# A change to a kernel

A Trainium2 kernel in raw Bass. Each change is traced through the code before it is run; then its result is given, and at the end why.

## The inputs

From the reference program:

~~~python
kernel_name = 'mk_macaron_d1_jaxref_r8_b7d470'
_drawn_inputs = setup_inputs
def setup_inputs(seed: int=0):
    np.random.seed(seed)
    _w = jnp.asarray
    def _L0_attn_setup():
        import jax, jax.numpy as jnp
        import numpy as np
        B, T, C = (4, 512, 128)
        H = 16
        D = C // H
        W_SCALE = 0.02
        key = jax.random.key(seed)
        ks = jax.random.split(key, 9)
        inp = {'x': jax.random.normal(ks[0], (B, T, C), dtype=jnp.float32)}
        for i, nm in enumerate(['q', 'k', 'v', 'o']):
            inp[f'W{nm}'] = jax.random.normal(ks[1 + i], (C, C), dtype=jnp.float32) * W_SCALE
            inp[f'b{nm}'] = jnp.zeros((C,), dtype=jnp.float32)
        return inp
    _L0_attn_in = _L0_attn_setup()
    def _L0_ffn_setup():
        import jax, jax.numpy as jnp
        import numpy as np
        E = 8
        K = 2
        CAP_FACTOR = 1.0
        key = jax.random.key(seed)
        k0, k1, k2, k3 = jax.random.split(key, 4)
        B, S, M, H = (4, 256, 128, 512)
        x = jax.random.normal(k0, (B, S, M), jnp.float32)
        wg = jax.random.normal(k1, (M, E), jnp.float32) * 0.02
        w1 = jax.random.normal(k2, (E, M, H), jnp.float32) * 0.02
        b1 = jnp.zeros((E, H), jnp.float32)
        w2 = jax.random.normal(k3, (E, H, M), jnp.float32) * 0.02
        b2 = jnp.zeros((E, M), jnp.float32)
        return {'x': x, 'wg': wg, 'w1': w1, 'b1': b1, 'w2': w2, 'b2': b2}
    _L0_ffn_in = _L0_ffn_setup()
    _d = {'L0_attn_x': _L0_attn_in['x'], 'L0_attn_Wq': _L0_attn_in['Wq'], 'L0_attn_bq': _L0_attn_in['bq'], 'L0_attn_Wk': _L0_attn_in['Wk'], 'L0_attn_bk': _L0_attn_in['bk'], 'L0_attn_Wv': _L0_attn_in['Wv'], 'L0_attn_bv': _L0_attn_in['bv'], 'L0_attn_Wo': _L0_attn_in['Wo'], 'L0_attn_bo': _L0_attn_in['bo'], 'L0_ffn_wg': _L0_ffn_in['wg'], 'L0_ffn_w1': _L0_ffn_in['w1'], 'L0_ffn_b1': _L0_ffn_in['b1'], 'L0_ffn_w2': _L0_ffn_in['w2'], 'L0_ffn_b2': _L0_ffn_in['b2']}
    _x0 = _d['L0_attn_x']
    _d['L0_attn_x'] = jax.random.normal(jax.random.fold_in(jax.random.key(seed), 1), (8, 512, 128), dtype=_x0.dtype)
    del _x0
    return _d
def setup_inputs(seed=0):
    import zlib
    import numpy as np
    out = dict(_drawn_inputs(seed))
    spreads = {'L0_attn_bq': (0.0, 2.0),
     'L0_attn_bk': (0.0, 2.0),
     'L0_attn_bv': (0.0, 0.369),
     'L0_attn_bo': (0.0, 0.1),
     'L0_ffn_b1': (0.0, 0.381),
     'L0_ffn_b2': (0.0, 0.1)}
    factors = {'L0_attn_Wq': 37.826, 'L0_attn_Wk': 23.844, 'L0_attn_Wv': 8.0}
    for name, (base, spread) in spreads.items():
        noise = np.random.default_rng([zlib.crc32(name.encode()), seed]).standard_normal(out[name].shape)
        drawn = base * np.exp(spread * noise) if base else spread * noise
        out[name] = jnp.asarray(drawn.astype(out[name].dtype))
    for name, factor in factors.items():
        out[name] = (out[name] * factor).astype(out[name].dtype)
    return out
~~~

## The kernel

This version passes the check below. Parts that the changes do not touch are left out, as marked.

~~~python
import concourse.bass as bass
from concourse import mybir
from contextlib import ExitStack
F32 = mybir.dt.float32
F32R = mybir.dt.float32r
BF16 = mybir.dt.bfloat16
I32 = mybir.dt.int32
ALU = mybir.AluOpType
ACT = mybir.ActivationFunctionType
AX = mybir.AxisListType.X
P = 128
NB, SEQ, C = 8, 512, 128
N = NB * SEQ
NT = N // P
GT = SEQ // P
NG = NT // GT
E, K, H = 8, 2, 512
HC = H // P
CAP = K * N // E
NCH = CAP // P
NSB = E * CAP // 512
HEADS, HD = 16, 8
EPS = 1e-5
FAR = -3e38
RSQRT_SEED = 1597463007.0
class Chain:
    def __init__(self, eng, sem):
        self.eng, self.sem, self.n, self.turns = eng, sem, 0, 0
    def add(self, ins):
        ins.then_inc(self.sem, 1)
        self.n += 1
    def wait(self):
        self.eng.wait_ge(self.sem, self.turns + self.n)
    def then(self, ins):
        self.add(ins)
        self.wait()
    def enter(self, i, count):
        self.start, self.count, self.turns = self.n, count, i * count
    def leave(self, turns):
        assert self.n - self.start == self.count, (self.n - self.start, self.count)
        self.n, self.turns = self.start + turns * self.count, 0
def macaron(nc, x_in, Wq, bq, Wk, bk, Wv, bv, Wo, bo, wg, w1, b1, w2, b2, out):
    ctx = ExitStack()
    with ctx:
        def sb(name, shape, dt=F32):
            return ctx.enter_context(nc.sbuf_tensor(name, shape, dt))
        def scoped(stage, name, shape, dt=F32):
            return stage.enter_context(nc.sbuf_tensor(name, shape, dt))
        def sem(name):
            return ctx.enter_context(nc.semaphore(name))
        def sems(name, n):
            return [sem(f"{name}{i}") for i in range(n)]
        xf = x_in.rearrange("b s c -> (b s) c")
        of = out.rearrange("b s c -> (b s) c")
        xn_dram = nc.dram_tensor("xn_dram", (N, C), F32, kind="Internal").ap()
        y_dram = nc.dram_tensor("y_dram", (E * CAP, C), F32, kind="Internal").ap()
        def rows(dram, at, tiles=GT):
            return dram[bass.ds(at, tiles * P), :].rearrange("(t p) c -> p t c", p=P)
        ident = sb("ident", [P, P])
        tri = sb("tri", [P, P], BF16)
        ones_bf = sb("ones_bf", [P, P], BF16)
        iota_lo = sb("iota_lo", [P, P])
        prefer = sb("prefer", [P, E])
        iota_hi = sb("iota_hi", [P, NCH])
        expert_base = sb("expert_base", [P, E])
        token_id = sb("token_id", [P, NT])
        carry = sb("carry", [P, E, K * NT])
        head_mask = sb("head_mask", [P, HEADS])
        block_mask = sb("block_mask", [P, P])
        ones_row = sb("ones_row", [2, P])
        ones2 = sb("ones2", [2, P], F32R)
        part01 = sb("part01", [2, 2])
        wg_sb = sb("wg_sb", [P, E])
        WT = sb("WT", [P, 4, C])
        bcol = sb("bcol", [P, E * HC + E + 1])
        nbq = sb("nbq", [P, 1])
        brow = sb("brow", [2, 3, C])
        bhi = sb("bhi", [2, 3, C], F32R)
        blo = sb("blo", [2, 3, C], F32R)
        bsum = sb("bsum", [2, 3, C])
        bpair = sb("bpair", [2, 3, C], F32R)
        wres = sb("wres", [P, E, 4, H], F32R)
        wst = [sb(f"wst{i}", [P, 4, H], F32R) for i in range(2)]
        x_sb = sb("x_sb", [P, NT, C])
        stats = sb("stats", [P, NT, 6])
        mean = sb("mean", [P, NT])
        nw = sb("nw", [P, 5, NT])
        rstd = sb("rstd", [P, NT])
        nmr = sb("nmr", [P, NT])
        gate = sb("gate", [P, K, NT])
        slot = sb("slot", [P, K, NT], I32)
        gidx = sb("gidx", [P, E * NCH], I32)
        bank = [ctx.enter_context(nc.psum_tensor(f"bank{i}", [P, 512], F32)) for i in range(8)]
        consts = sem("consts")
        const_chain = sem("const_chain")
        small_in = sems("small_in", 3)
        x_arrived = sems("x_arrived", 2)
        stats_done = sems("stats_done", 2)
        exp_raw_in = sems("exp_raw_in", 2)
        exp_hi = sem("exp_hi")
        exp_lo = sem("exp_lo")
        WT_ps = sem("WT_ps")
        WT_sb = sem("WT_sb")
        bpair_done = sem("bpair_done")
        dve_step = sem("dve_step")
        act_step = sem("act_step")
        rstd_done = sem("rstd_done")
        norm_dve = sem("norm_dve")
        norm_act = sem("norm_act")
        turned = sems("turned", 2)
        xnT_out = sems("xnT_out", 2)
        logits_done = sems("logits_done", 2)
        xn_stored = sems("xn_stored", 2)
        gap_done = sem("gap_done")
        exp_gap = sem("exp_gap")
        onehot_done = sem("onehot_done")
        counts_done = sem("counts_done")
        lo_ready = sem("lo_ready")
        lo_used = sem("lo_used")
        inverse_done = sem("inverse_done")
        gathered = sems("gathered", 4)
        w_loaded = sems("w_loaded", 2)
        xT_ready = sem("xT_ready")
        xh_ready = sem("xh_ready")
        xl_ready = sem("xl_ready")
        h_ready = sems("h_ready", HC)
        hf_ready = sems("hf_ready", HC)
        hh_ready = sems("hh_ready", HC)
        hl_ready = sems("hl_ready", HC)
        up_done = sem("up_done")
        yT_ready = sem("yT_ready")
        ytr_ready = sem("ytr_ready")
        y_ready = sem("y_ready")
# ... lines 134 to 149 left out
            ch.then(dve.tensor_scalar(y.bitcast(I32), v.bitcast(I32), -0.5, RSQRT_SEED, ALU.mult, ALU.add))
            for turn in range(3):
                ch.then(dve.tensor_tensor(a, y, y, ALU.mult))
                ch.then(dve.tensor_tensor(a, a, half, ALU.mult))
                ch.then(dve.scalar_tensor_tensor(out_ap if turn == 2 else y, a, 1.5, y, ALU.add, ALU.mult))
            ch.then(dve.scalar_tensor_tensor(nmr_ap, mean_ap, -1.0, out_ap, ALU.mult, ALU.mult))
        NBIAS = E * HC + E + 1
        class Route:
            def __init__(self, f, stage):
                self.f = f
                new = lambda name, shape, dt=F32: scoped(stage, f"{name}_{f}", shape, dt)
                self.L = new("logits", [P, NT, E])
                self.w = new("ranked", [P, NT, E])
                self.m = new("first", [P, NT])
                self.m2 = new("second", [P, NT])
                self.top = new("top", [P, NT])
                self.gap = new("gap", [P, NT])
                self.e2 = new("exp_gap_sb", [P, NT])
                self.choice = new("choice", [P, E, K, NT], BF16)
                self.pos = new("pos", [P, E, K * NT])
                self.cum = new("cum", [P, E, K * NT])
                self.base = new("base", [P, K * NT])
                self.at = new("at", [P, K * NT])
                self.at_i = new("at_i", [P, K * NT], I32)
                self.valid = new("valid", [P, K * NT])
                self.slotf = new("slotf", [P, K * NT])
                self.lof = new("lof", [P, K * NT])
                self.hif = new("hif", [P, K * NT])
                self.hi_oh = new("hi_oh", [P, K * NT, NCH])
                self.hi_tok = new("hi_tok", [P, K * NT, E * NCH], F32R)
                self.lo = new("lo", [P, 8, P], F32R)
                self.xns = new("xns", [P, 2, GT, C])
                self.xnT = new("xnT", [P, 2, SEQ])
            def sync(self, sp):
                f = self.f
                with sp.Fori(0, NG // 2) as i:
                    for u in range(2):
                        g = 2 * i + u
                        sp.wait_ge(norm_dve, NG * f + g + 1)
                        sp.wait_ge(norm_act, NG * f + g + 1)
                        sp.dma_start(rows(xn_dram, g * SEQ), self.xns[:, u]).then_inc(xn_stored[u], 16)
                for e in range(2):
                    if f == 0:
                        sp.wait_ge(exp_lo, e + 1)
                    sp.dma_start(wst[e][:].bitcast(F32), wres[:, e].bitcast(F32)).then_inc(w_loaded[e], 16)
                for u in range(2):
                    sp.wait_ge(xn_stored[u], 16 * NG // 2 * (f + 1))
                    sp.wait_ge(w_loaded[u], 16 * (E // 2 * f + 1))
            def scalar(self, act):
                f = self.f
                act.wait_ge(rstd_done, f + 1)
                with act.Fori(0, NG // 2) as i:
                    for u in range(2):
                        g = 2 * i + u
                        act.wait_ge(xn_stored[u], 16 * (NG // 2 * f + i))
                        act.wait_ge(turned[u], NG // 2 * f + i)
                        act.wait_ge(rstd_done, f + 1)
                        t = GT * g + GT - 1
                        nc.scalar.activation(self.xns[:, u, GT - 1], x_sb[:, bass.ds(t, 1), :].rearrange("p a c -> p (a c)"), ACT.Identity,
                                             bias=nmr[:, bass.ds(t, 1)], scale=rstd[:, bass.ds(t, 1)]).then_inc(norm_act, 1)
                    for u in range(2):
                        act.wait_ge(turned[u], NG // 2 * f + i + 1)
                        act.wait_ge(logits_done[u], NG // 2 * f + i)
                        nc.scalar.copy(self.xnT[:, u], bank[u][:]).then_inc(xnT_out[u], 1)
                act.wait_ge(gap_done, f + 1)
                nc.scalar.activation(self.e2[:], self.gap[:], ACT.Exp).then_inc(exp_gap, 1)
            def tensor(self, pe):
                f = self.f
                with pe.Fori(0, NG // 2) as i:
                    for u in range(2):
                        g = 2 * i + u
                        pe.wait_ge(norm_dve, NG * f + g + 1)
                        pe.wait_ge(norm_act, NG * f + g + 1)
                        pe.wait_ge(xnT_out[u], NG // 2 * f + i)
                        for t in range(GT):
                            last = nc.tensor.transpose(bank[u][:, t * P:(t + 1) * P], self.xns[:, u, t], ident[:])
                        last.then_inc(turned[u], 1)
                    for u in range(2):
                        g = 2 * i + u
                        pe.wait_ge(xnT_out[u], NG // 2 * f + i + 1)
                        for t in range(GT):
                            last = nc.tensor.matmul(bank[2][:, bass.ds((GT * g + t) * E, E)], self.xnT[:, u, t * P:(t + 1) * P],
                                                    wg_sb[:], start=True, stop=True)
                        last.then_inc(logits_done[u], 1)
                pe.wait_ge(onehot_done, f + 1)
                flat = self.choice[:].rearrange("p e k t -> p (e k t)")
                nc.tensor.matmul(bank[3][:], tri[:], flat, start=True, stop=True)
                nc.tensor.matmul(bank[4][:], ones_bf[:], flat, start=True, stop=True).then_inc(counts_done, 1)
                for j in range(K * NT):
                    pe.wait_ge(lo_ready, K * NT * f + j + 1)
                    nc.tensor.matmul(bank[5][:, 0:E * NCH], self.lo[:, j % 8], self.hi_tok[:, j],
                                     start=(j == 0), stop=(j == K * NT - 1)).then_inc(lo_used, 1)
            def vector(self, dve, ch):
                f = self.f
                layer_norm_scalars(ch, dve, stats, mean[:], rstd[:], nmr[:], [nw[:, q] for q in range(4)])
                dve.tensor_copy(nw[:, 4, 0:1], nmr[:, 0:1]).then_inc(rstd_done, 1)
                with dve.Fori(0, NG // 2) as i:
                    for u in range(2):
                        g = 2 * i + u
                        dve.wait_ge(xn_stored[u], 16 * (NG // 2 * f + i))
                        dve.wait_ge(turned[u], NG // 2 * f + i)
                        for tt in range(GT - 1):
                            t = GT * g + tt
                            last = dve.tensor_scalar(self.xns[:, u, tt], x_sb[:, bass.ds(t, 1), :].rearrange("p a c -> p (a c)"),
                                                     mean[:, bass.ds(t, 1)], rstd[:, bass.ds(t, 1)], ALU.subtract, ALU.mult)
                        last.then_inc(norm_dve, 1)
                for u in range(2):
# ... lines 257 to 311 left out
                gf = lambda k: gate[:, k]
                ch.then(dve.tensor_scalar(self.top[:], e2[:], 1.0, None, ALU.add))
                ch.then(dve.reciprocal(gap[:], self.top[:]))
                vk = lambda k: self.valid[:, k * NT:(k + 1) * NT]
                ch.add(dve.scalar_tensor_tensor(gf(0), gap[:], 0.5, vk(0), ALU.mult, ALU.mult))
                ch.then(dve.tensor_tensor(e2[:], e2[:], gap[:], ALU.mult))
                ch.then(dve.scalar_tensor_tensor(gf(1), e2[:], 0.5, vk(1), ALU.mult, ALU.mult))
                dve.wait_ge(lo_used, K * NT * (f + 1))
                ch.then(dve.tensor_copy(gidx[:], bank[5][:, 0:E * NCH]))
        class Experts:
            def __init__(self, f, stage):
                self.f, self.b = f, NSB * f
                new = lambda name, shape, dt=F32: scoped(stage, f"{name}_{f}", shape, dt)
                self.xg = new("xg", [P, 4, GT, C])
                self.xh = new("xh", [P, 2, 512], F32R)
                self.xl = new("xl", [P, 2, 512], F32R)
                self.hf = new("hf", [P, HC, 512])
                self.hh = new("hh", [P, 2, HC, 512], F32R)
                self.hl = new("hl", [P, 2, HC, 512], F32R)
                self.yT = new("yT", [P, 512])
                self.y_sb = new("y_sb", [P, 2, GT, C])
            def schedule(self, eng, step, warm=2):
                step(0, 0)
                step(0, 1)
                with eng.Fori(0, 3) as i:
                    for r in range(2, 6):
                        step(i, r)
                for r in range(2, 6):
                    step(3, r)
            @staticmethod
            def has(i, r, d):
                if isinstance(i, int):
                    return 0 <= 4 * i + r - d < NSB
                return True
            def sync(self, sp):
                def step(i, r):
                    s = 4 * i + r
                    if self.has(i, r, 2):
                        sp.wait_ge(y_ready, self.b + s - 1)
                        sp.dma_start(rows(y_dram, (s - 2) * 512), self.y_sb[:, r % 2]).then_inc(y_stored[r % 2], 16)
                    if r % 2 == 0 and not (isinstance(i, int) and (s < 2 or s + 2 >= NSB)):
                        slot_ = (r // 2 + 1) % 2
                        sp.wait_ge(hl_free, self.b + s)
                        sp.dma_start(wst[slot_][:].bitcast(F32), wres[:, bass.ds(2 * i + r // 2 + 1, 1)].rearrange("p a w n -> p (a w) n").bitcast(F32)).then_inc(w_loaded[slot_], 16)
                self.schedule(sp, step)
                for u in range(2):
                    sp.wait_ge(y_stored[u], 16 * NSB // 2 * (self.f + 1))
            def gpsimd(self, gp):
                for s in range(NSB):
                    S = self.b + s
                    if S >= 4:
                        gp.wait_ge(xT_ready, S - 3)
                    for t in range(GT):
                        j = GT * s + t
                        gp.indirect_dma_start(out=self.xg[:, s % 4, t], out_offset=None, in_=xn_dram,
                                              in_offset=bass.IndirectOffsetOnAxis(ap=gidx[:, j:j + 1], axis=0)).then_inc(gathered[s % 4], 16)
            def tensor(self, pe):
                f, b = self.f, self.b
                def turn(i, r):
                    pe.wait_ge(gathered[r % 4], 64 * (4 * f + i + r // 4 + 1))
                    pe.wait_ge(xl_ready, b + 4 * i + r)
                    for t in range(GT):
                        last = nc.tensor.transpose(bank[0][:, t * P:(t + 1) * P], self.xg[:, r % 4, t], ident[:])
                    last.then_inc(xT_ready, 1)
                def up(i, r, c):
                    w = wst[(r // 2) % 2]
                    s = 4 * i + r
                    if c == 0:
                        pe.wait_ge(xl_ready, b + s + 1)
                        pe.wait_ge(w_loaded[(r // 2) % 2], 16 * (4 * f + i + r // 4 + 1))
                    pe.wait_ge(hf_ready[c], b + s)
                    at = slice(c * P, (c + 1) * P)
                    nc.tensor.matmul(bank[1 + c][:], w[:, 0, at], self.xh[:, r % 2], start=True, stop=False)
                    nc.tensor.matmul(bank[1 + c][:], w[:, 0, at], self.xl[:, r % 2], start=False, stop=False)
                    nc.tensor.matmul(bank[1 + c][:], w[:, 2, at], self.xh[:, r % 2], start=False, stop=True).then_inc(h_ready[c], 1)
                def down(i, r, c):
                    w = wst[(r // 2) % 2]
                    s = 4 * i + r
                    pe.wait_ge(hl_ready[c], b + s + 1)
                    if c == 0:
                        pe.wait_ge(yT_ready, b + s)
                    at = slice(c * P, (c + 1) * P)
                    nc.tensor.matmul(bank[5][:], w[:, 1, at], self.hh[:, r % 2, c], start=(c == 0), stop=False)
                    nc.tensor.matmul(bank[5][:], w[:, 1, at], self.hl[:, r % 2, c], start=False, stop=False)
                    last = nc.tensor.matmul(bank[5][:], w[:, 3, at], self.hh[:, r % 2, c], start=False, stop=(c == HC - 1))
                    if c == HC - 1:
                        last.then_inc(hl_free, 1)
                def back(i, r):
                    s = 4 * i + r
                    pe.wait_ge(yT_ready, b + s + 1)
                    pe.wait_ge(y_ready, b + s)
                    for t in range(GT):
                        last = nc.tensor.transpose(bank[6][:, t * P:(t + 1) * P], self.yT[:, t * P:(t + 1) * P], ident[:])
                    last.then_inc(ytr_ready, 1)
                def step(i, r):
                    for c in range(HC):
                        if self.has(i, r, 0):
                            up(i, r, c)
                        if c == 0 and self.has(i, r, 2):
                            back(i, r - 2)
                        if self.has(i, r, 1):
                            down(i, r - 1, c)
                        if c == 0 and self.has(i, r, -1):
                            turn(i, r + 1)
                turn(0, 0)
                self.schedule(pe, step)
            def scalar(self, act):
                f, b = self.f, self.b
                def high(i, r):
                    act.wait_ge(xT_ready, b + 4 * i + r + 1)
                    nc.scalar.copy(self.xh[:, r % 2], bank[0][:]).then_inc(xh_ready, 1)
                def step(i, r):
                    s = 4 * i + r
                    if self.has(i, r, 2):
                        act.wait_ge(hl_free, b + s - 1)
                        act.wait_ge(ytr_ready, b + s - 2)
                        e = 2 * i + (r - 2) // 2
                        act.wait_ge(WT_sb, 2)
                        nc.scalar.activation(self.yT[:], bank[5][:], ACT.Identity,
                                             bias=bcol[:, bass.ds(E * HC + e, 1)]).then_inc(yT_ready, 1)
                    for c in range(HC):
                        if self.has(i, r, 0):
                            act.wait_ge(h_ready[c], b + s + 1)
                            act.wait_ge(hl_ready[c], b + s)
                            e = 2 * i + r // 2
                            bias = bcol[:, bass.ds(HC * e + c, 1)]
                            act.wait_ge(WT_sb, 2)
                            one = nc.scalar.activation(self.hf[:, c], bank[1 + c][:], ACT.Relu, bias=bias)
                            if c == HC - 1:
                                one = nc.scalar.activation(self.hh[:, r % 2, c], bank[1 + c][:], ACT.Relu, bias=bias)
                            one.then_inc(hf_ready[c], 1)
                        if c == 0 and self.has(i, r, -1):
                            high(i, r + 1)
                high(0, 0)
                self.schedule(act, step)
            def vector(self, dve):
                f, b = self.f, self.b
                def low(i, r):
                    dve.wait_ge(xh_ready, b + 4 * i + r + 1)
                    dve.tensor_tensor(self.xl[:, r % 2], bank[0][:], self.xh[:, r % 2].bitcast(F32), ALU.subtract).then_inc(xl_ready, 1)
                def step(i, r):
                    s = 4 * i + r
                    here = self.has(i, r, 0)
                    def h_high(c):
                        dve.wait_ge(hf_ready[c], b + s + 1)
                        dve.tensor_copy(self.hh[:, r % 2, c], self.hf[:, c]).then_inc(hh_ready[c], 1)
                    def h_low(c):
                        if c < HC - 1:
                            dve.wait_ge(hh_ready[c], b + s + 1)
                        else:
                            dve.wait_ge(hf_ready[c], b + s + 1)
                        dve.tensor_tensor(self.hl[:, r % 2, c], self.hf[:, c], self.hh[:, r % 2, c].bitcast(F32), ALU.subtract).then_inc(hl_ready[c], 1)
                    if here:
                        h_high(0)
                    if self.has(i, r, 2):
                        u = r % 2
                        dve.wait_ge(ytr_ready, b + s - 1)
                        dve.wait_ge(y_stored[u], 16 * (8 * f + 2 * i + (r - 2) // 2))
                        dve.tensor_copy(self.y_sb[:, u].rearrange("p t c -> p (t c)"), bank[6][:]).then_inc(y_ready, 1)
                    if here:
                        h_low(0)
                    if self.has(i, r, -1):
                        low(i, r + 1)
                    if here:
                        h_high(1)
                        h_high(2) if False else None
                        h_low(1)
                        h_high(2)
                        h_low(2)
                        h_low(3)
                low(0, 0)
# ... lines 483 to 504 left out
        class Attention:
# ... lines 506 to 526 left out
            def gather(self, gp):
                f = self.f
                for n in range(NG):
                    u = n % 2
                    if f * NG + n >= 2:
                        gp.wait_ge(yg_used[u], (NG * f + n) // 2)
                    for k in range(K):
                        for t in range(GT):
                            gp.indirect_dma_start(out=self.yg[:, u, k, t], out_offset=None, in_=y_dram,
                                                  in_offset=bass.IndirectOffsetOnAxis(ap=slot[:, k, GT * n + t:GT * n + t + 1], axis=0)).then_inc(yg_in[u], 16)
            def tensor(self, pe):
                def turn(u, n, i):
                    pe.wait_ge(a_norm, n + 1)
                    pe.wait_ge(a_anT, n)
                    for t in range(GT):
                        last = nc.tensor.transpose(bank[0][:, t * P:(t + 1) * P], self.an[:, u, t], ident[:])
                    last.then_inc(a_turned, 1)
# ... lines 544 to 556 left out
                def keysum(u, n, i):
                    pe.wait_ge(a_kk, n + 1)
                    pe.wait_ge(ones_col, 1)
                    pe.wait_ge(a_vact, n + 1)
                    pe.wait_ge(a_kvs, n)
                    for t in range(GT):
                        last = nc.tensor.matmul(bank[4][:, 0:C + 1], self.kk[:, u, t], self.vv[:, u, t], start=(t == 0), stop=(t == GT - 1))
                    last.then_inc(a_kv, 1)
                def query(u, n, i):
                    pe.wait_ge(a_kvs, n + 1)
                    pe.wait_ge(a_qT, n + 1)
                    pe.wait_ge(a_at, n)
                    for t in range(GT):
                        at = slice(t * P, (t + 1) * P)
                        nc.tensor.matmul(bank[5][:, at], self.qT[:, u, at], self.kv[:, u, 0:C], start=True, stop=True)
                        last = nc.tensor.matmul(bank[6][:, t * HEADS:(t + 1) * HEADS], self.qT[:, u, at],
                                                self.kv[:, u, C:C + HEADS], start=True, stop=True)
                    last.then_inc(a_num, 1)
                def turn_out(u, n, i):
                    pe.wait_ge(a_at, n + 1)
                    pe.wait_ge(a_atT, n)
                    for t in range(GT):
                        last = nc.tensor.transpose(bank[7][:, t * P:(t + 1) * P], self.an[:, u, t], ident[:])
                    last.then_inc(a_att, 1)
                def project(u, n, i):
                    pe.wait_ge(a_atT, n + 1)
                    pe.wait_ge(a_x2, n)
                    pe.wait_ge(a_qact, 2 * i + 2)
                    for t in range(GT):
                        at = slice(t * P, (t + 1) * P)
                        nc.tensor.matmul(bank[1][:, at], self.atT[:, u, at], WT[:, 3], start=True, stop=False)
                        last = nc.tensor.matmul(bank[1][:, at], ones2[:], bpair[:, 2], start=False, stop=True)
                    last.then_inc(a_o, 1)
# ... lines 590 to 593 left out
            def scalar(self, act, ch):
                def norm(u, n, i):
                    act.wait_ge(a_x1, i + 1)
                    for t in range(GT):
                        q = GT * u + t
                        last = nc.scalar.activation(self.an[:, u, t], self.x1[:, u, t], ACT.Identity,
                                                    bias=self.rsa[:, 1, q:q + 1], scale=self.rsa[:, 0, q:q + 1])
                    last.then_inc(a_norm, 1)
                def anT_out(u, n, i):
                    act.wait_ge(a_turned, n + 1)
                    nc.scalar.copy(self.anT[:, u], bank[0][:]).then_inc(a_anT, 1)
                def q_act(u, n, i):
                    act.wait_ge(a_q, n + 1)
                    bias = bcol[:, NBIAS - 1:NBIAS]
                    ch.add(nc.scalar.activation(self.ex[:, u], bank[1][:], ACT.Relu, bias=nbq[:], scale=-1.0))
                    nc.scalar.activation(self.re_[:, u], bank[1][:], ACT.Relu, bias=bias)
                    ch.wait()
                    nc.scalar.activation(self.ex[:, u], self.ex[:, u], ACT.Exp, scale=-1.0).then_inc(a_qact, 1)
                def k_act(u, n, i):
                    act.wait_ge(a_k, n + 1)
                    act.wait_ge(a_qT, n + 1)
                    ch.add(nc.scalar.activation(self.ex[:, u], bank[2][:], ACT.Relu, scale=-1.0))
                    nc.scalar.activation(self.re_[:, u], bank[2][:], ACT.Relu)
                    ch.wait()
                    nc.scalar.activation(self.ex[:, u], self.ex[:, u], ACT.Exp, scale=-1.0).then_inc(a_kact, 1)
                    nc.scalar.copy(self.vv[:, u, :, 0:C], bank[3][:].rearrange("p (t c) -> p t c", c=C)).then_inc(a_vact, 1)
                def atT_out(u, n, i):
                    act.wait_ge(a_att, n + 1)
                    nc.scalar.copy(self.atT[:, u], bank[7][:]).then_inc(a_atT, 1)
                with act.Fori(0, NG // 2) as i:
                    ch.enter(i, 4)
                    for part in (norm, anT_out, q_act, k_act, atT_out):
                        for u in range(2):
                            part(u, 2 * i + u, i)
                ch.leave(NG // 2)
            def front(self, dve, ch, i):
                for u in range(2):
                    n = 2 * i + u
                    dve.wait_ge(yg_in[u], 128 * (i + 1))
                    for t in range(GT):
                        tt = GT * n + t
                        xt = x_sb[:, bass.ds(tt, 1), :].rearrange("p a c -> p (a c)")
                        ch.add(dve.scalar_tensor_tensor(self.x1[:, u, t], self.yg[:, u, 0, t], gate[:, 0, bass.ds(tt, 1)], xt, ALU.mult, ALU.add))
                    ch.wait()
                    for t in range(GT):
                        tt = GT * n + t
                        ch.add(dve.scalar_tensor_tensor(self.x1[:, u, t], self.yg[:, u, 1, t], gate[:, 1, bass.ds(tt, 1)], self.x1[:, u, t], ALU.mult, ALU.add))
                    dve.tensor_copy(self.nwa[:, 4, 0:1], self.yg[:, u, 1, GT - 1, 0:1]).then_inc(yg_used[u], 1)
                ch.wait()
# ... lines 643 to 648 left out
            FRONT = 16 + 8 + 7 + 3 + 9 + 1
            def vector(self, dve, ch):
                def q_sum(u, n, i):
                    dve.wait_ge(a_qact, n + 1)
                    dve.tensor_tensor(self.qT[:, u], self.ex[:, u], self.re_[:, u], ALU.add).then_inc(a_qT, 1)
                def k_sum(u, n, i):
                    dve.wait_ge(a_kact, n + 1)
                    dve.tensor_tensor(self.kk[:, u].rearrange("p t c -> p (t c)"), self.ex[:, u], self.re_[:, u], ALU.add).then_inc(a_kk, 1)
                def kv_mask(u, n, i):
                    dve.wait_ge(a_kv, n + 1)
                    ch.add(dve.tensor_tensor(self.kv[:, u, 0:C], bank[4][:, 0:C], block_mask[:], ALU.mult))
                    ch.add(dve.tensor_tensor(self.kv[:, u, C:C + HEADS], head_mask[:], bank[4][:, C:C + 1].to_broadcast([P, HEADS]), ALU.mult))
                    ch.wait()
                    dve.tensor_copy(self.nwa[:, 4, 1:2], self.kv[:, u, 0:1]).then_inc(a_kvs, 1)
                def divide(u, n, i):
                    dve.wait_ge(a_num, n + 1)
                    ch.then(dve.tensor_scalar(self.den[:, u], bank[6][:, 0:GT * HEADS].rearrange("p (t h) -> p t h", h=HEADS), 1e-6, None, ALU.max))
                    ch.then(dve.reciprocal(self.den[:, u], self.den[:, u]))
                    dve.tensor_tensor(self.an[:, u].rearrange("p t (h d) -> p (t h) d", d=HD), bank[5][:].rearrange("p (a d) -> p a d", d=HD),
                                      self.den[:, u].rearrange("p t h -> p (t h)").unsqueeze(2).to_broadcast([P, GT * HEADS, HD]), ALU.mult).then_inc(a_at, 1)
                def residual(u, n, i):
                    dve.wait_ge(a_o, n + 1)
                    ch.add(dve.tensor_tensor(x_sb[:, bass.ds(GT * n, GT), :], bank[1][:].rearrange("p (t c) -> p t c", c=C), self.x1[:, u], ALU.add))
                    ch.wait()
                    dve.tensor_copy(self.nwa[:, 4, 2:3], self.x1[:, u, 0, 0:1]).then_inc(a_x2, 1)
                    for t in range(GT):
                        at = bass.ds(GT * n + t, 1)
                        ch.add(dve.bn_stats(stats[:, at].rearrange("p a s -> p (a s)"), x_sb[:, at].rearrange("p a c -> p (a c)")))
                with dve.Fori(0, NG // 2) as i:
# ... lines 678 to 685 left out
        def dve_chain(dve):
            if chain[0] is None:
                chain[0] = Chain(dve, dve_step)
            chain[0].eng = dve
            return chain[0]
        with ExitStack() as stage, nc.Block() as block:
            route = Route(0, stage)
            wexp_raw = scoped(stage, "wexp_raw", [P, 2, 2, H])
            wraw = scoped(stage, "wraw", [P, 4, C])
            brows = scoped(stage, "brows", [NBIAS, P])
            @block.sync
            def _(sp):
                with sp.Fori(0, NG // 2) as i:
                    for u in range(2):
                        sp.wait_ge(x_arrived[u], 16 * i)
                        sp.dma_start(x_sb[:, bass.ds((2 * i + u) * GT, GT), :], rows(xf, (2 * i + u) * SEQ)).then_inc(x_arrived[u], 16)
                with sp.Fori(0, E // 2) as i:
                    for u in range(2):
                        e = 2 * i + u
                        sp.wait_ge(exp_lo, 2 * i)
                        sp.dma_start(wexp_raw[:, u, 0], w1[bass.ds(e, 1)].rearrange("a m h -> m (a h)")).then_inc(exp_raw_in[u], 16)
                        sp.dma_start(wexp_raw[:, u, 1].rearrange("p (c m) -> p c m", m=C),
                                     w2[bass.ds(e, 1)].rearrange("a (c p) m -> p (a c) m", p=P)).then_inc(exp_raw_in[u], 16)
                route.sync(sp)
            @block.gpsimd
            def _(gp):
                ch = Chain(gp, const_chain)
                ch.add(nc.gpsimd.memset(ident[:], 0.0))
                ch.add(nc.gpsimd.memset(tri[:], 1.0))
                ch.add(nc.gpsimd.memset(head_mask[:], 1.0))
                ch.add(nc.gpsimd.memset(ones_row[:], 1.0))
                ch.add(nc.gpsimd.memset(part01[:], 0.0))
                ch.add(nc.gpsimd.memset(ones_bf[:], 1.0))
                ch.then(nc.gpsimd.memset(carry[:], 1.0))
                fl = dict(allow_small_or_imprecise_dtypes=True)
                ch.add(nc.gpsimd.affine_select(out=ident[:], in_=ident[:], compare_op=ALU.not_equal, fill=1.0, base=0, pattern=[[-1, P]], channel_multiplier=1))
                ch.add(nc.gpsimd.affine_select(out=tri[:], in_=tri[:], compare_op=ALU.is_ge, fill=0.0, base=0, pattern=[[1, P]], channel_multiplier=-1))
                ch.add(nc.gpsimd.affine_select(out=part01[:], in_=part01[:], compare_op=ALU.not_equal, fill=1.0, base=0, pattern=[[-1, 2]], channel_multiplier=1))
                ch.add(nc.gpsimd.memset(carry[:, :, 0:1], 0.0))
                ch.then(nc.gpsimd.affine_select(out=head_mask[:], in_=head_mask[:], compare_op=ALU.is_ge, fill=0.0, base=0, pattern=[[-HD, HEADS]], channel_multiplier=1))
                ch.then(nc.gpsimd.affine_select(out=head_mask[:], in_=head_mask[:], compare_op=ALU.is_ge, fill=0.0, base=HD - 1, pattern=[[HD, HEADS]], channel_multiplier=-1))
                ch.add(nc.gpsimd.tensor_copy(block_mask[:].rearrange("p (h d) -> p h d", d=HD), head_mask[:].unsqueeze(2).to_broadcast([P, HEADS, HD])))
                ch.add(nc.gpsimd.iota(iota_lo[:], pattern=[[1, P]], base=0, channel_multiplier=0, **fl))
                ch.add(nc.gpsimd.iota(prefer[:], pattern=[[-1, E]], base=E, channel_multiplier=0, **fl))
                ch.add(nc.gpsimd.iota(iota_hi[:], pattern=[[P, NCH]], base=0, channel_multiplier=0, **fl))
                ch.add(nc.gpsimd.iota(expert_base[:], pattern=[[CAP, E]], base=0, channel_multiplier=0, **fl))
                ch.then(nc.gpsimd.iota(token_id[:], pattern=[[P, NT]], base=0, channel_multiplier=1, **fl))
                nc.gpsimd.tensor_copy(ones2[:], ones_row[:]).then_inc(consts, 1)
                with gp.Fori(0, E // 2) as i:
                    for u in range(2):
                        gp.wait_ge(exp_hi, 2 * i + u + 1)
                        w = wres[:, bass.ds(2 * i + u, 1)].rearrange("p a w n -> p (a w) n")
                        nc.gpsimd.tensor_tensor(w[:, 2:4], wexp_raw[:, u], w[:, 0:2].bitcast(F32), ALU.subtract).then_inc(exp_lo, 1)
            @block.scalar
            def _(act):
                for j, W in enumerate((Wq, Wk, Wv, Wo)):
                    act.dma_start(wraw[:, j], W).then_inc(small_in[0], 16)
                act.dma_start(wg_sb[:], wg).then_inc(small_in[2], 16)
                act.dma_start(brows[0:E * HC], b1.rearrange("e (c p) -> (e c) p", p=P)).then_inc(small_in[1], 16)
                act.dma_start(brows[E * HC:E * HC + E], b2).then_inc(small_in[1], 16)
                act.dma_start(brows[NBIAS - 1:NBIAS], bq.rearrange("(a n) -> a n", a=1)).then_inc(small_in[1], 16)
                for j, bias in enumerate((bk, bv, bo)):
                    for row in range(2):
                        act.dma_start(brow[row:row + 1, j], bias.rearrange("(a n) -> a n", a=1)).then_inc(small_in[1], 16)
                act.wait_ge(WT_ps, 1)
                nc.scalar.copy(WT[:].rearrange("p w c -> p (w c)"), bank[6][:]).then_inc(WT_sb, 1)
                nc.scalar.copy(bcol[:], bank[7][:, 0:NBIAS])
                nc.scalar.mul(nbq[:], bank[7][:, NBIAS - 1:NBIAS], -1.0).then_inc(WT_sb, 1)
                with act.Fori(0, E // 2) as i:
                    for u in range(2):
                        act.wait_ge(exp_raw_in[u], 32 * (i + 1))
                        w = wres[:, bass.ds(2 * i + u, 1)].rearrange("p a w n -> p (a w) n")
                        nc.scalar.copy(w[:, 0:2], wexp_raw[:, u]).then_inc(exp_hi, 1)
                route.scalar(act)
            @block.tensor
            def _(pe):
                pe.wait_ge(consts, 1)
                pe.wait_ge(small_in[0], 64)
                for j in range(4):
                    nc.tensor.transpose(bank[6][:, j * P:(j + 1) * P], wraw[:, j], ident[:])
                pe.wait_ge(small_in[1], 16 * 9)
                nc.tensor.transpose(bank[7][:, 0:NBIAS], brows[:], ident[0:NBIAS, 0:NBIAS]).then_inc(WT_ps, 1)
                pe.wait_ge(small_in[2], 16)
                route.tensor(pe)
            @block.vector
            def _(dve):
                ch = dve_chain(dve)
                with dve.Fori(0, NG // 2) as i:
                    ch.enter(i, 2 * GT)
                    for u in range(2):
                        g = 2 * i + u
                        dve.wait_ge(x_arrived[u], 16 * (i + 1))
                        for t in range(GT):
                            at = bass.ds(GT * g + t, 1)
                            ch.add(dve.bn_stats(stats[:, at].rearrange("p a s -> p (a s)"), x_sb[:, at].rearrange("p a c -> p (a c)")))
                ch.leave(NG // 2)
                ch.wait()
                dve.wait_ge(consts, 1)
                dve.wait_ge(small_in[1], 16 * 9)
                ch.then(dve.tensor_copy(bhi[:], brow[:]))
                ch.add(dve.tensor_tensor(blo[:], brow[:], bhi[:].bitcast(F32), ALU.subtract))
                ch.then(dve.tensor_scalar(bsum[:], bhi[:].bitcast(F32), part01[:, 0:1], None, ALU.mult))
                ch.then(dve.scalar_tensor_tensor(bpair[:], blo[:].bitcast(F32), part01[:, 1:2], bsum[:], ALU.mult, ALU.add))
                route.vector(dve, ch)
        def experts_block(f):
            with ExitStack() as stage, nc.Block() as block:
                experts = Experts(f, stage)
                @block.sync
                def _(sp):
                    experts.sync(sp)
                @block.gpsimd
                def _(gp):
                    experts.gpsimd(gp)
                @block.tensor
                def _(pe):
                    experts.tensor(pe)
                @block.scalar
                def _(act):
                    experts.scalar(act)
                @block.vector
                def _(dve):
                    experts.vector(dve)
# ... lines 808 to 811 left out
            def _(gp):
                nc.gpsimd.memset(attention.vv[:, :, :, C:C + 1], 1.0).then_inc(ones_col, 1)
                attention.gather(gp)
            @block.tensor
            def _(pe):
                attention.tensor(pe)
            @block.scalar
            def _(act):
                attention.scalar(act, Chain(act, act_step))
            @block.vector
            def _(dve):
                attention.vector(dve, dve_chain(dve))
# ... lines 824 to 826 left out
            def _(sp):
                route.sync(sp)
            @block.scalar
            def _(act):
                route.scalar(act)
            @block.tensor
            def _(pe):
                route.tensor(pe)
            @block.vector
            def _(dve):
                route.vector(dve, dve_chain(dve))
        experts_block(1)
        with ExitStack() as stage, nc.Block() as block:
            last_sum = Attention(stage, 1)
            @block.gpsimd
            def _(gp):
                last_sum.gather(gp)
            @block.vector
            def _(dve):
                ch = dve_chain(dve)
                with dve.Fori(0, NG // 2) as i:
                    ch.enter(i, 2 * GT)
                    for u in range(2):
# ... lines 850 to 852 left out
                        for t in range(GT):
                            tt = GT * n + t
                            xt = x_sb[:, bass.ds(tt, 1), :].rearrange("p a c -> p (a c)")
                            ch.add(dve.scalar_tensor_tensor(last_sum.x1[:, u, t], last_sum.yg[:, u, 0, t], gate[:, 0, bass.ds(tt, 1)], xt, ALU.mult, ALU.add))
                        ch.wait()
                        for t in range(GT):
                            tt = GT * n + t
                            last = dve.scalar_tensor_tensor(last_sum.x1[:, u, t], last_sum.yg[:, u, 1, t], gate[:, 1, bass.ds(tt, 1)], last_sum.x1[:, u, t], ALU.mult, ALU.add)
                        last.then_inc(yg_used[u], 1)
                ch.leave(NG // 2)
            @block.sync
            def _(sp):
                with sp.Fori(0, NG // 2) as i:
                    for u in range(2):
                        sp.wait_ge(yg_used[u], NG // 2 + i + 1)
                        sp.dma_start(rows(of, (2 * i + u) * SEQ), last_sum.x1[:, u]).then_inc(out_stored[u], 16)
                for u in range(2):
                    sp.wait_ge(out_stored[u], 16 * NG // 2)
_INS = ["L0_attn_x", "L0_attn_Wq", "L0_attn_bq", "L0_attn_Wk", "L0_attn_bk", "L0_attn_Wv", "L0_attn_bv", "L0_attn_Wo",
        "L0_attn_bo", "L0_ffn_wg", "L0_ffn_w1", "L0_ffn_b1", "L0_ffn_w2", "L0_ffn_b2"]
_OUTS = [((8, 512, 128), "float32")]
def kernel(**inputs):
# ... lines 875 to 880 left out
    for name in _INS:
        a = _np.ascontiguousarray(inputs[name])
        arrays[f"in_{name}"] = a
        args.append(nc.dram_tensor(f"in_{name}", a.shape, _mybir.dt.from_np(a.dtype), kind="ExternalInput").ap())
    for i, (shape, dtype) in enumerate(_OUTS):
        args.append(nc.dram_tensor(f"out_{i}", shape, _mybir.dt.from_np(_np.dtype(dtype)), kind="ExternalOutput").ap())
# ... lines 887 to 890 left out
~~~

## The check

Each version is built for the chip and then run in the instruction-level simulator with its race detector on. The run must end, and the outputs must be finite and agree with the reference within bounds. A version can fail by a data race, a semaphore race, a deadlock, NaN or inf, wrong values, a read of memory that it has not written, or a refusal by the build. The simulator fills memory that was never written with NaN and refuses most reads of bytes that still belong to an earlier tile.

## Change 1, to the kernel above

~~~diff
--- before.py
+++ after.py
@@ -72,7 +72,7 @@
         part01 = sb("part01", [2, 2])
         wg_sb = sb("wg_sb", [P, E])
         WT = sb("WT", [P, 4, C])
-        bcol = sb("bcol", [P, E * HC + E + 1])
+        bcol = sb("bcol", [P, E * (HC + 1) + 1])
         nbq = sb("nbq", [P, 1])
         brow = sb("brow", [2, 3, C])
         bhi = sb("bhi", [2, 3, C], F32R)
@@ -80,6 +80,7 @@
         bsum = sb("bsum", [2, 3, C])
         bpair = sb("bpair", [2, 3, C], F32R)
         wres = sb("wres", [P, E, 4, H], F32R)
+        bst = [sb(f"bst{i}", [P, HC + 1]) for i in range(2)]
         wst = [sb(f"wst{i}", [P, 4, H], F32R) for i in range(2)]
         x_sb = sb("x_sb", [P, NT, C])
         stats = sb("stats", [P, NT, 6])
@@ -192,9 +193,12 @@
                     if f == 0:
                         sp.wait_ge(exp_lo, e + 1)
                     sp.dma_start(wst[e][:].bitcast(F32), wres[:, e].bitcast(F32)).then_inc(w_loaded[e], 16)
+                    if f == 0:
+                        sp.wait_ge(WT_sb, 2)
+                    sp.dma_start(bst[e][:], bcol[:, e * (HC + 1):(e + 1) * (HC + 1)]).then_inc(w_loaded[e], 16)
                 for u in range(2):
                     sp.wait_ge(xn_stored[u], 16 * NG // 2 * (f + 1))
-                    sp.wait_ge(w_loaded[u], 16 * (E // 2 * f + 1))
+                    sp.wait_ge(w_loaded[u], 32 * (E // 2 * f + 1))
             def scalar(self, act):
                 f = self.f
                 act.wait_ge(rstd_done, f + 1)
@@ -203,7 +207,6 @@
                         g = 2 * i + u
                         act.wait_ge(xn_stored[u], 16 * (NG // 2 * f + i))
                         act.wait_ge(turned[u], NG // 2 * f + i)
-                        act.wait_ge(rstd_done, f + 1)
                         t = GT * g + GT - 1
                         nc.scalar.activation(self.xns[:, u, GT - 1], x_sb[:, bass.ds(t, 1), :].rearrange("p a c -> p (a c)"), ACT.Identity,
                                              bias=nmr[:, bass.ds(t, 1)], scale=rstd[:, bass.ds(t, 1)]).then_inc(norm_act, 1)
@@ -353,6 +356,8 @@
                         slot_ = (r // 2 + 1) % 2
                         sp.wait_ge(hl_free, self.b + s)
                         sp.dma_start(wst[slot_][:].bitcast(F32), wres[:, bass.ds(2 * i + r // 2 + 1, 1)].rearrange("p a w n -> p (a w) n").bitcast(F32)).then_inc(w_loaded[slot_], 16)
+                        sp.wait_ge(yT_ready, self.b + s)
+                        sp.dma_start(bst[slot_][:], bcol[:, bass.ds((2 * i + r // 2 + 1) * (HC + 1), HC + 1)]).then_inc(w_loaded[slot_], 16)
                 self.schedule(sp, step)
                 for u in range(2):
                     sp.wait_ge(y_stored[u], 16 * NSB // 2 * (self.f + 1))
@@ -378,7 +383,7 @@
                     s = 4 * i + r
                     if c == 0:
                         pe.wait_ge(xl_ready, b + s + 1)
-                        pe.wait_ge(w_loaded[(r // 2) % 2], 16 * (4 * f + i + r // 4 + 1))
+                        pe.wait_ge(w_loaded[(r // 2) % 2], 32 * (4 * f + i + r // 4 + 1))
                     pe.wait_ge(hf_ready[c], b + s)
                     at = slice(c * P, (c + 1) * P)
                     nc.tensor.matmul(bank[1 + c][:], w[:, 0, at], self.xh[:, r % 2], start=True, stop=False)
@@ -425,17 +430,13 @@
                     if self.has(i, r, 2):
                         act.wait_ge(hl_free, b + s - 1)
                         act.wait_ge(ytr_ready, b + s - 2)
-                        e = 2 * i + (r - 2) // 2
-                        act.wait_ge(WT_sb, 2)
                         nc.scalar.activation(self.yT[:], bank[5][:], ACT.Identity,
-                                             bias=bcol[:, bass.ds(E * HC + e, 1)]).then_inc(yT_ready, 1)
+                                             bias=bst[(r // 2 + 1) % 2][:, HC:HC + 1]).then_inc(yT_ready, 1)
                     for c in range(HC):
                         if self.has(i, r, 0):
                             act.wait_ge(h_ready[c], b + s + 1)
                             act.wait_ge(hl_ready[c], b + s)
-                            e = 2 * i + r // 2
-                            bias = bcol[:, bass.ds(HC * e + c, 1)]
-                            act.wait_ge(WT_sb, 2)
+                            bias = bst[(r // 2) % 2][:, c:c + 1]
                             one = nc.scalar.activation(self.hf[:, c], bank[1 + c][:], ACT.Relu, bias=bias)
                             if c == HC - 1:
                                 one = nc.scalar.activation(self.hh[:, r % 2, c], bank[1 + c][:], ACT.Relu, bias=bias)
@@ -749,7 +750,10 @@
                         act.dma_start(brow[row:row + 1, j], bias.rearrange("(a n) -> a n", a=1)).then_inc(small_in[1], 16)
                 act.wait_ge(WT_ps, 1)
                 nc.scalar.copy(WT[:].rearrange("p w c -> p (w c)"), bank[6][:]).then_inc(WT_sb, 1)
-                nc.scalar.copy(bcol[:], bank[7][:, 0:NBIAS])
+                by_expert = bcol[:, 0:E * (HC + 1)].rearrange("p (e c) -> p e c", c=HC + 1)
+                nc.scalar.copy(by_expert[:, :, 0:HC], bank[7][:, 0:E * HC].rearrange("p (e c) -> p e c", c=HC))
+                nc.scalar.copy(by_expert[:, :, HC], bank[7][:, E * HC:E * HC + E])
+                nc.scalar.copy(bcol[:, NBIAS - 1:NBIAS], bank[7][:, NBIAS - 1:NBIAS])
                 nc.scalar.mul(nbq[:], bank[7][:, NBIAS - 1:NBIAS], -1.0).then_inc(WT_sb, 1)
                 with act.Fori(0, E // 2) as i:
                     for u in range(2):
~~~

### Trace

1. The hunks, in order.
 - `bcol` is respelled `E * (HC + 1) + 1`, which is 41 columns, as before.
 - New `bst[0..1]`, each `[P, 5]` F32.
 - `Route.sync`: adds a `WT_sb` wait when f is 0 and a DMA `bst[e] <- bcol[:, 5e:5e+5]` on `w_loaded[e]`; the closing wait becomes `32 * (...)`.
 - `Route.scalar`: the `rstd_done` wait inside the loop goes.
 - `Experts.sync`: adds a wait on `yT_ready` and a `bst[slot_]` DMA on `w_loaded[slot_]`.
 - `up`: the threshold is 32 per load.
 - `Experts.scalar`: two `WT_sb` waits go; biases come from `bst`.
 - Setup on ACT: `bcol` is written by three copies in an expert-major layout.

2. Layout of `bcol`. The PSUM source is the transpose of `brows`: columns 0..31 are b1 at 4e+c, 32..39 are b2, and 40 is bq. The first copy takes `[P,8,4]` into `by_expert[:, :, 0:HC]`, so b1 of expert e lands at 5e..5e+3. The second takes eight columns into `by_expert[:, :, HC]`, at 5e+4 (step 5, fp32). The third writes column 40. For e=0 that is 0..4, for e=3 15..19, for e=7 35..39. All 41 columns are written. `q_act` reads `bcol[:, NBIAS - 1:NBIAS]`, column 40, unchanged. The shapes match pairwise and ScalarE may read PSUM and write SBUF with a stepped pattern whose partition is dim 0.

3. Are the `bcol` copies finished when SP's first `bst` DMA reads? The copies have no increment; the following `nc.scalar.mul(nbq[:] ...).then_inc(WT_sb, 1)` has the second one. `WT_sb` gets exactly two increments, so `sp.wait_ge(WT_sb, 2)` needs the `mul` to complete. The Trainium skill, on PSUM, states that the ScalarE queue is strict FIFO, and an engine-attached increment fires at completion. The copies stand in front of the `mul`, so they are covered. Can this wait hang? `WT_sb` needs `WT_ps`, which needs `consts` and `small_in`, fed by GpSimd and by ACT's own DMAs. None depends on SP. For f=1 the wait is absent, but SP passed it in the first block and nothing writes `bcol` again in the printed lines.

4. Counts of `w_loaded`. NSB is 8*1024/512 = 16. Reloads come at even s with register i: s = 2, 4, 6, 8, 10, 12. The integer calls s=0, 14 and 16 are excluded by `s < 2 or s + 2 >= NSB`. For r=2, `slot_` is (1+1)%2 = 0; for r=4 it is 1. That is three reloads per slot plus the initial load: four loads, 128 counts per slot per layer.
 - PE at s=0: slot 0, 32*1, expert 0. At s=2: slot 1, 32. At s=4: slot 0, r//4=1, so 64, expert 2, loaded at SP step s=2.
 - Middle, s=6 (i=1, r=2): slot 1, 64, expert 3, loaded at s=4 as 2*0+2+1 = 3.
 - Last, s=15 (i=3, r=3): slot 1, 128, expert 7, loaded at s=12 as 2*2+2+1 = 7.
 - Layer 1 starts at 32*5 = 160 = 128 + 32, as both `Route.sync` and `up` ask.

5. Two DMAs now share one semaphore. Can a wait be met by the wrong increments? The DMA page warns that a later DMA's early completions can fill an earlier one's count. The only waits are at multiples of 32, the sum of every increment issued on that slot so far. The next pair on the slot is issued after `sp.wait_ge(hl_free, self.b + s)`. For s=4, slot 1, that means blocks 2 and 3 are through `down`, and PE took its 32-wait at `up` of those blocks before that in program order. So no increment of the next load can precede the wait of the present one.

6. Overwriting of `bst` while ACT still reads it. At SP step s=2 slot 0 is rewritten; expert 0 served blocks 0 and 1. The reads of column HC are the `yT` activations. `sp.wait_ge(yT_ready, self.b + s)` asks for 2, thus block 1's `yT` completed. The Relu reads for blocks 0 and 1 come earlier on ACT's FIFO, and also feed `hf_ready`, `hl_ready`, `down` and `hl_free`. At s=12, slot 1 (expert 5, blocks 10 and 11), the wait asks for 12, again block 11. In layer 1, b=16 shifts both sides alike. All readers are done before the write.

7. Does the new `yT_ready` wait close a cycle? SP at step s waits for `yT` of block s-1, which ACT issues at the start of step s+1. That needs `hl_free` at b+s, finished by PE in step s, and `ytr_ready` at b+s-1, from `back(s-2)` in PE step s. PE step s uses expert s/2, loaded two steps earlier; the pending load serves block s+2. Take s=2: ACT step 3 needs PE step 2, which needs expert 1 from the initial load. ACT step 2 needs `h_ready` of block 2, `hl_ready` of block 1 and `xT_ready` for block 3, none of which needs SP's reload.
 Could DVE be stuck on a store that SP has not reached? DVE step s writes y of block s-2 and needs the store of block s-4, issued at SP step s-2. DVE step s+1 needs the store of s-3, from SP step s-1. Both precede the blocking point. At s=12 the same distances hold. There is no cycle.

8. Is ACT ordered after the `bst` DMA now that its `WT_sb` waits are gone? ACT never waits on `w_loaded`. The Relu waits `h_ready[c] >= b + s + 1`, incremented by the third matmul of `up(c)`, which follows PE's 32-multiple wait at c == 0. So both DMAs of the load have landed before the increment. The `yT` read comes later for the same block and waits `hl_free`. The removed waits guarded `bcol`, which these instructions no longer read; `q_act` follows long after ACT's copies, with intervening blocks.

9. Slot choice on ACT. Relu uses `(r // 2) % 2`: r=0,1 give 0, r=2,3 give 1, r=4,5 give 0; 4i adds two experts, so parity holds. `yT` belongs to block s-2 and uses `(r // 2 + 1) % 2`: r=2 gives 0 (expert 0 when i=0), r=4 gives 1. In the tail, r=4 and 5 with i=3 are blocks 14 and 15, slot 1, expert 7. Right in all cases, and column HC is b2.

10. The removed `rstd_done` wait. `act.wait_ge(rstd_done, f + 1)` still stands before the `Fori` on the same engine, and the threshold does not depend on i. `nmr` and `rstd` get no further write in the printed loop of that block, so the earlier wait covers every trip. Any write in the left-out part of `vector` cannot be judged here.

11. Layer boundary. In `Route.sync` for f=1, `bst[e]` is rewritten without a wait. SP ended the first experts block on all `y_stored`, each store following `y_ready`, `ytr_ready` and `yT_ready` of its block, so ACT's last `bst` reads are finished.

12. Operands. The `bst` DMA moves 128 partitions by 20 contiguous bytes, both sides fp32 in SBUF, with the dynamic start from `bass.ds` up to 7*5 = 35, ending at 40 inside 41. Bias operands are `[P,1]` fp32. The two `bst` tensors hold 40 bytes per partition.

13. Weighing. No step leaves a fault open. The riskiest new access is the reload of `bst[slot_]` under ACT's late `yT` read; it is closed by `sp.wait_ge(yT_ready, self.b + s)`. The forecast is that the version passes; the residue is the left-out lines of `__init__`, `vector` and `experts_block`.

Verdict before the run: it passes the check (chance of passing: 92 in 100).

### Result

The version passed the check.

## Why change 1 passed

A near version deadlocked:

~~~text
DeadlockException: Deadlock detected!
simulate(): machine quiescent with 5 timeline(s) still parked — deadlock:
  Core 0: SP waits for an instruction of its own.
  The program has branches, so an instruction said to be still to come may never run.
  Core 0: SP is stuck at I-3049 (EventSemaphore, just after kernel.py:198): w_loaded0 (Sem140) is 144 and must be >= 160. SP I-3760 (DMACopy, kernel.py:358) would add 16, but comes 12 instructions after this wait, on the same engine; 1 more instruction would add to it.
[cut]
~~~

From that version to this one:

~~~diff
--- before.py
+++ after.py
@@ -193,5 +193,5 @@
                     if f == 0:
                         sp.wait_ge(exp_lo, e + 1)
-                        sp.dma_start(wst[e][:].bitcast(F32), wres[:, e].bitcast(F32)).then_inc(w_loaded[e], 16)
+                    sp.dma_start(wst[e][:].bitcast(F32), wres[:, e].bitcast(F32)).then_inc(w_loaded[e], 16)
                     if f == 0:
                         sp.wait_ge(WT_sb, 2)
~~~

The easiest place to break is the count on `w_loaded`. Each load is now two DMAs of 16, so both the Route wait `32 * (E // 2 * f + 1)` and the wait in `up` expect the weight copy and the `bst` copy every time, in both layers. One slot gets an initial pair and three reload pairs per layer: 4 × 32 = 128. Layer 1 begins by asking for 128 + 32 = 160.

The near version keeps the `wst[e]` copy under `if f == 0:`, while the `bst[e]` copy stays outside. The first Route pass still reaches 32. In the second, only `bst[0]` adds, giving 128 + 16 = 144, exactly the message's `w_loaded0` value against `>= 160`. The increment it names as still to come sits on SP itself, after the wait, so SP waits for itself. Here the `wst[e]` copy runs for both f, and the count closes.

Reuse of `bst[slot_]` is held by `sp.wait_ge(yT_ready, self.b + s)`, since ACT reads column HC in the `yT` activation after `hl_free` has been raised. Dropping that wait: not run. The deciding rule, that the increments SP needs from its own instructions must already be issued before its wait, comes from the code and the message.

The trace in hindsight. The forecast was right. Step 4 decided it, with 128 + 32 = 160 for layer 1 in both the Route wait and `up`; steps 5 and 6 closed the shared semaphore and the reuse of `bst`. The recount gives reloads at s = 2, 4, 6, 8, 10, 12, three per slot, experts 2 to 7, and 144 without the layer-1 weight copy. Step 3 takes the completion of the `bcol` copies from ACT's strict FIFO and the increment on the `mul`; the simulator accepts this order. Step 10 leaves writes in the left-out part of `vector` open; the pass settles that doubt for the simulator only, as it does the cycle question of step 7.

To carry over. When a second DMA joins a semaphore whose thresholds run across layers, recount every increment in each layer, and check that both DMAs of a pair stand under the same condition as the wait that expects them.
